# A change to a kernel

A Trainium2 kernel in raw Bass. Each change is traced through the code before it is run; then its result is given, and at the end why.

## The inputs

From the reference program:

~~~python
kernel_name = 'mk_adj_resnorm_d2_adj_r2_55b89d'
~~~

The reference program's inputs, by name, type and shape:

~~~text
x: float32 [8, 1024, 384]
adj: float32 [8, 1024, 1024]
L0_gnn_wq: float32 [384, 384]
L0_gnn_bq: float32 [384]
L0_gnn_wk: float32 [384, 384]
L0_gnn_bk: float32 [384]
L0_gnn_wv: float32 [384, 384]
L0_gnn_bv: float32 [384]
L0_gnn_wo: float32 [384, 384]
L0_gnn_bo: float32 [384]
L0_gnn_w1: float32 [384, 1536]
L0_gnn_b1: float32 [1536]
L0_gnn_w2: float32 [1536, 384]
L0_gnn_b2: float32 [384]
L0_gnn_alpha1: float32 [384]
L0_gnn_gamma1: float32 [384]
L0_gnn_alpha2: float32 [384]
L0_gnn_gamma2: float32 [384]
L1_gnn_Wq: float32 [384, 384]
L1_gnn_bq: float32 [384]
L1_gnn_Wk: float32 [384, 384]
L1_gnn_bk: float32 [384]
L1_gnn_Wv: float32 [384, 384]
L1_gnn_bv: float32 [384]
L1_gnn_beta: float32 []
~~~

## The kernel

This version passes the check below. Parts that the changes do not touch are left out, as marked.

~~~python
from contextlib import ExitStack
import concourse.bass as bass
from concourse import mybir
F32 = mybir.dt.float32
F32R = mybir.dt.float32r
ALU = mybir.AluOpType
ACT = mybir.ActivationFunctionType
P = 128
B, N, D = 8, 1024, 384
FF = 1536
QT = N // P
KT = D // P
CH = 512
NC = N // CH
TPC = CH // P
FT = FF // P
HEADS = (8, 12)
HD = (D // HEADS[0], D // HEADS[1])
GROUP = (2, 4)
VCOL = (64, 32)
RMS_EPS, LN_EPS = 1e-6, 1e-5
MASKED = -9e15
BIG = 3.0e38
STEPS = [QT * h for h in HEADS]
STEP0 = [0, STEPS[0]]
NSTEP = sum(STEPS)
GROUPS = [STEPS[l] // GROUP[l] for l in (0, 1)]
GROUP0 = [0, GROUPS[0]]
NGROUP = sum(GROUPS)
QK = 2 * KT
UNITS = ([("x", k, 0) for k in range(KT)] + [("qk", u, 0) for u in range(2)] + [("v", t, 0) for t in range(2)]
         + [("x", k, 1) for k in range(KT)] + [("v", 2, 0)] + [("qk", u, 1) for u in range(2)]
         + [("qk", 2, 0), ("qk", 2, 1), ("v", TPC - 1, 0)] + [("qk", u, c) for u in range(3, QK) for c in range(NC)]
         + [("v", t, 1) for t in range(TPC, QT)])
PROJ = len(UNITS)
SPLIT = PROJ - QT
VLATE = PROJ - TPC
LATE = (4, 3)
PE_LATE = ({-3: (0, 1), -1: (2, 3)}, {-3: (1,), -2: (2, 3)})
DVE_LATE = ({-2: (0, 1), -1: (2,), 0: (3,)}, {-3: (1,), -2: (2, 3)})
NEXT = KT + 2
TR = 2 * NC * KT
HU = NC * FT
LAST = 4
HIDDEN_AHEAD = 3
YS = HU - LAST - 1
ROOTS = 4 * QT
AHEAD = 3
TS = AHEAD + 1
PTS = 8
AS = 2
ADJ_USES = QT // AS
NORM_STEPS = (6, 10, 14)
NORM_LAST = (7, 8, 9)
def done(kind, i, c):
    return UNITS.index((kind, i, c)) + 1
def splits_through(n):
    return sum(kind != "v" for kind, _, _ in UNITS[0:n + 1])
def bank_of(l, n):
    if n >= VLATE - 2 * l:
        return (7, 4, 5, 6, 4, 7)[n - VLATE + 2] if l == 1 else (6, 4, 5, 7)[n - VLATE]
    return ((7, 4, 5, 6, 0, 1, 2, 3) if l == 1 else (2, 3, 0, 1, 4, 5, 6, 7))[n % 8]
def last_in_bank(l, n, bank):
    return max((m for m in range(n) if bank_of(l, m) == bank), default=None)
def head_tile(h):
    return h // (P // HD[1])
EXTRA = HEADS[0] - 2
TAIL = 64 - HD[0]
def pair_col(is_k, part, pair):
    return ((2 * is_k + part) * HEADS[0] // 2 + pair) * N
def stack_col(is_k, h):
    return (is_k * HEADS[1] + h) * N
STACK_ROWS = (((0, 0), (1, 32)), ((0, 0), (1, 64)))
SHIFTED_TO = (64, 32)
HELPED = (5, 12)
COPIES = ([(u, 1, (0, 1)) for u in range(QK)],
          [(u, c, (part,)) for c in range(NC) for part in range(2) for u in range(2)]
          + [(u, 1, (part,)) for u in range(2, QK) for part in range(2)])
BIASES = 2 * 4 + 2 + 2
def halved(layer, m):
    return layer == 1 and m == 0
def stack_dmas(layer, m, is_k):
    moves = []
    for c in range(NC if halved(layer, m) else 1):
        if layer == 0:
            for half in range(2):
                for part in range(2):
                    moves.append((64 * half + HD[0], TAIL, part, pair_col(is_k, part, HEADS[0] // 2 - 1),
                                  64 * half + TAIL * m, c))
        else:
            for j in range(P // HD[1]):
                for part, row in STACK_ROWS[is_k]:
                    moves.append((j * HD[1], HD[1], part, stack_col(is_k, m * (P // HD[1]) + j), row, c))
    return [move + (int((i + 1) * HELPED[0] // HELPED[1] > i * HELPED[0] // HELPED[1]),) for i, move in enumerate(moves)]
def stack_sem(layer, m, is_k):
    return 2 if (layer, m, is_k) == (1, KT - 1, 1) else is_k
def staged(layer, m, s, queue):
    tiles = [(l, i) for l in range(layer + 1) for i in range(KT if l < layer else m + 1)]
    return 16 * sum(d[-1] == queue for l, i in tiles for w in range(2) if stack_sem(l, i, w) == s
                    for d in stack_dmas(l, i, w))
def gnn_kernel(nc, x, adj, wq0, bq0, wk0, bk0, wv0, bv0, wo, bo, w1, b1, w2, b2, al1, ga1, al2, ga2,
               wq1, bq1, wk1, bk1, wv1, bv1, beta, out):
    with ExitStack() as ctx:
        def sb(name, shape, dt=F32, at=ctx):
            return at.enter_context(nc.sbuf_tensor(name, shape, dt))
        def sem(name):
            return ctx.enter_context(nc.semaphore(name))
        def dram(name, shape):
            return nc.dram_tensor(name, shape, F32, kind="Internal").ap()
        d_qk = dram("split_qk", [2, KT, 2, P, 2 * KT * P])
        d_v = dram("split_v", [2, P, 2 * KT * D])
        d_o = dram("split_o", [P, 2 * KT * D])
        d_ff = dram("split_ff", [FT, P, 2 * 2 * KT * P])
        X = sb("X", [P, QT, D])
        O = sb("O", [P, QT, D])
        V = sb("V", [P, QT, D])
# ... lines 117 to 126 left out
        OT = sb("OT", [P, 2, P])
# ... lines 128 to 134 left out
        arena = sb("arena", [P, 24 * N], F32R)
# ... lines 136 to 138 left out
        wv = sb("wv", [P, 2, KT, D], F32R, proj)
# ... lines 140 to 142 left out
        PT = sb("PT", [P, PTS, QT, P], at=attn)
        T = sb("T", [P, TS, N], at=attn)
        sb("below_wqk", [P, P + P], at=attn)
        maskt = sb("maskt", [P, N], at=attn)
        A = sb("A", [P, AS, N], at=attn)
# ... lines 148 to 156 left out
        ps = ctx.enter_context(nc.psum_tensor("ps", [P, 8, CH], F32))
        def f32(ap):
            return ap.bitcast(F32)
# ... lines 160 to 174 left out
        x_in = [sem(f"x_in{t}") for t in range(QT)]
        wqk_in = [sem(f"wqk_in{i}") for i in range(4)]
        wv_in = sem("wv_in")
        proj_ready = sem("proj_ready")
        proj_hi = sem("proj_hi")
        proj_done = sem("proj_done")
        stacked = [[sem(f"stacked_{w}_{e}") for w in ("q", "k", "last")] for e in ("sync", "gpsimd")]
        shifted = [sem("shifted_q"), sem("shifted_k")]
        adj_in = [sem(f"adj_in{i}") for i in range(AS)]
        mask_step = sem("mask_step")
        mask_ready = sem("mask_ready")
        scores_ready = sem("scores_ready")
        sum_ready = sem("sum_ready")
# ... lines 188 to 227 left out
        def rows(w):
            return w.rearrange("(k p) n -> p k n", p=P)
        PIECES = []
# ... lines 231 to 241 left out
        PW = 2 * KT * D
        EARLY = 3
        LATER = [6, *range(7, len(PIECES)), 3, 4, 5]
        IN_START = 2
        def split_at():
            return arena[:, 16 * N + KT * D:16 * N + KT * D + PW]
        def third_unit(i):
            return arena[:, 20 * N + i * 2 * KT * P:20 * N + (i + 1) * 2 * KT * P]
        def raw_at(i):
            return raw[i] if i < EARLY else R0[:]
        def split_view(i, part):
            s = split_at()
            kind = PIECES[i][3]
            if kind == "cols":
                return s.rearrange("p (m h k c) -> p h k m c", m=KT, h=2, k=KT)[:, part]
            if kind == "rows":
                return s.rearrange("p (h k n) -> p h k n", h=2, k=KT)[:, part]
            return s.rearrange("p (f h n) -> p h f n", f=KT, h=2)[:, part]
        def raw_view(i):
            v = raw_at(i)
            if PIECES[i][3] == "cols":
                return v.rearrange("p (k m c) -> p k m c", k=KT, m=KT)
            return v.rearrange("p (k n) -> p k n", k=KT)
# ... lines 265 to 278 left out
        def piece_outs(i):
            return len(PIECES[i][2])
        EARLY_OUT = 16 * sum(piece_outs(i) for i in range(EARLY))
        def later_out_through(k):
            return 16 * sum(piece_outs(i) for i in LATER[0:k + 1])
        def stack(is_k, h):
            c = stack_col(is_k, h)
            return arena[0:96, c:c + N]
        def half_rows(is_k, part, h):
            r, c = 64 * (h % 2), pair_col(is_k, part, h // 2)
            return arena[r:r + HD[0], c:c + N]
        def v_cols(layer, h):
            return slice(h * HD[layer], (h + 1) * HD[layer])
        def last_of_group(layer, s):
            return s < STEPS[layer] and s % GROUP[layer] == GROUP[layer] - 1
        def wait_alone(eng, sem_, value):
            eng.wait_ge(sem_, value)
            eng.sem_inc(waits_passed, 1)
        def unit_weights(sp, l, u):
            sp.dma_start(f32(wqk[:, u % 4, :]), d_qk[l, u // 2, u % 2]).then_inc(wqk_in[u % 4], 16)
        def first_weights(sp, l, units):
            for u in units:
                if u < 2:
                    unit_weights(sp, l, u)
            sp.dma_start(f32(wv[:]).rearrange("p h k n -> p (h k n)"), d_v[l]).then_inc(wv_in, 16)
            for u in units:
                if u >= 2:
                    unit_weights(sp, l, u)
        def store_and_next(sp, b, t):
            sp.wait_ge(x_free, b * QT + t + 1)
            nb = (b + 1) % B
            sp.dma_start(X[:, t, :], x[nb, t * P:(t + 1) * P, :]).then_inc(x_in[t], 16)
            sp.wait_ge(out_ready, b * QT + t + 1)
            sp.dma_start(out[b, t * P:(t + 1) * P, :], O[:, t, :]).then_inc(out_done[t], 16)
        def copy_stacks(eng, b, l, u, chunk, parts, mine):
            m, is_k = u // 2, u % 2
            cols = slice(chunk * CH, (chunk + 1) * CH) if halved(l, m) else slice(0, N)
            n = done("qk", u, chunk)
            if parts == (0,):
                wait_alone(eng, proj_hi, b * 2 * SPLIT + l * SPLIT + splits_through(n - 1))
            else:
                wait_alone(eng, proj_done, b * 2 * PROJ + l * PROJ + n)
            for row, n, part, col, at, c, queue in stack_dmas(l, m, is_k):
                if queue == mine and part in parts and (c == chunk or not halved(l, m)):
                    eng.dma_start(f32(arena[at:at + n, col + cols.start:col + cols.stop]),
                                  f32(staging(l, u, part)[row:row + n, cols])
                                  ).then_inc(stacked[queue][stack_sem(l, m, is_k)], 16)
        def shift_unit(copy, u):
            is_k, at = u % 2, SHIFTED_TO[u % 2]
            for j in range(P // HD[1]):
                col = stack_col(is_k, u // 2 * (P // HD[1]) + j)
                mm = copy(arena[at:at + HD[1], col:col + N], f32(staging(1, u, 0)[j * HD[1]:(j + 1) * HD[1], :]))
            mm.then_inc(shifted[is_k], 1)
        def wait_stacks(eng, b, l, m, is_k):
            for s in (is_k,) if stack_sem(l, m, is_k) == is_k else (is_k, 2):
                for queue in range(2):
                    eng.wait_ge(stacked[queue][s], b * staged(1, KT - 1, s, queue) + staged(l, m, s, queue))
        def o_space(i):
            return O[:].rearrange("p t n -> p (t n)")[:, i * N:(i + 1) * N]
        def staging(l, u, part):
            if l != 1:
                return arena[:, pair_col(u % 2, part, u // 2):pair_col(u % 2, part, u // 2) + N]
            if u != QK - 1:
                return stg[:, u % 2, part, :]
            return o_space(2 * part).bitcast(F32R)
        def adj_rows(l, t):
            return o_space(1) if l == 1 and t == 0 else A[:, (t + 1 - l) % AS, :]
        def t_slot(l, s):
            if l == 0:
                return T0[:, s % TS, :]
            return PT[:, 2 + s, :, :].rearrange("p k q -> p (k q)") if s < 2 else T[:, s % TS, :]
        def pt_slot(i):
            return (i + PTS // 2) % PTS
        def acts_b(l, i):
            return i % 4 == 1 if l == 1 else i % 2 == 1
        def scores_at(l, i):
            ahead = ((3,), (3, 4), (), (3,))[i % 4] if l == 1 else (AHEAD,)
            return [i + a for a in ahead if i + a < STEPS[l]]
        def exps_at(l, i):
            ahead = ((2,), (2, 3), (), (2,))[i % 4] if l == 1 and i >= 0 else (2,)
            return [i + a for a in ahead if i + a < STEPS[l]]
        def products_at(l, i):
            g = (i - l) // GROUP[l] - 1
            return g if (i - l) % GROUP[l] == 0 and 0 <= g < GROUPS[l] else None
        def t_bank(i, part):
            return 4 + (2 * i + part) % 3
        def pt_half(l, i, part):
            dst, src = PT[:, pt_slot(i), :, :], ps[:, t_bank(i, part), :]
            if l == 0:
                return dst[:, :, part * 64:part * 64 + 64], src.rearrange("p (k q) -> p k q", k=QT)
            return dst[:, part * 4:part * 4 + 4, :], src.rearrange("p (k q) -> p k q", k=4)
        def evacs_b(l, i, by):
            return sum(acts_b(l, j) == by for j in range(i))
        def wait_evac_b(eng, b, l, i, by):
            count = sum(evacs_b(l_, STEPS[l_], by) for l_ in (0, 1))
            eng.wait_ge(pt_evacB[by], b * count + l * evacs_b(0, STEPS[0], by) + evacs_b(l, i, by))
        def copied_at(l, i):
            G = GROUP[l]
            return i // G - 1 if G < i < STEPS[l] + G and i % G == G - 1 else None
        def scaled_at(l, i):
            return copied_at(l, i - l)
        def rms(link, b, idx, t, gain):
            nc.vector.wait_ge(rms_ready, b * 2 * QT + idx + 1)
            link(nc.vector.scalar_tensor_tensor(out=O[:, t, :], in0=O[:, t, :], scalar=stat[:, t, 2:3], in1=gain,
                                                op0=ALU.mult, op1=ALU.mult))
        def row_stats(src, t):
            nc.vector.bn_stats(stat[:, t, 4:10], src).then_inc(stats_step, 1)
        def row_variance(b, idx, t):
            wait_alone(nc.vector, stats_step, b * 2 * QT + idx + 1)
            nc.vector.bn_aggr(stat[:, t, 10:12], stat[:, t, 4:10]).then_inc(var_ready, 1)
        def norms_at(i):
            tiles = [(t, NORM_LAST if t == QT - 1 else NORM_STEPS) for t in range(QT)]
            return [(t, part) for t, after in tiles for part in range(3) if i == (t + 1) * HEADS[1] - 1 + after[part]]
        def layer_norm(b, src, dst, idx, t):
            nc.vector.wait_ge(ln_ready, b * 2 * QT + idx + 1)
            return nc.vector.tensor_scalar(dst, src, stat[:, t, 10:11], stat[:, t, 12:13], ALU.subtract, ALU.mult)
        def inverse_root(pool, b, n, src, eps, dst):
            nc.gpsimd.tensor_tensor(src, src, eps, ALU.add).then_inc(root_step, 1)
            pool.wait_ge(root_step, b * ROOTS + n)
            return nc.gpsimd.tensor_tensor(dst, src, powc, ALU.pow)
        def lo_tr(dve, b, k):
            c, kt = k % (NC * KT) // KT, k % KT
            dve.wait_ge(tr_hi, b * TR + k + 1)
            dve.tensor_tensor(xT1[:, c, 1, kt, :], ps[:, tr_bank(k), :], f32(xT1[:, c, 0, kt, :]), ALU.subtract
                              ).then_inc(tr_lo, 1)
        def tail_sum(dve, b, t):
            dve.wait_ge(pre2_ready, b * QT + t + 1)
            dve.wait_ge(y_rows, b * QT + t + 1)
            dve.tensor_tensor(O[:, t, :], ps[:, t % TPC, 0:D], O[:, t, :], ALU.add).then_inc(res_ready, 1)
        def tail_norms(dve, b, link, t):
            rms(link, b, QT + t, t, al2_b)
            dve.wait_ge(pool_step, b * QT + t + 1)
            link(dve.tensor_tensor(O[:, t, :], O[:, t, :], X[:, t, :], ALU.add))
            row_stats(O[:, t, :], t)
            row_variance(b, t, t)
        def tail_end(dve, b, t):
            layer_norm(b, O[:, t, :], X[:, t, :], t, t).then_inc(x_ready, 1)
        def lo_unit(dve, b, l, n):
            kind, i, c = UNITS[n]
            src, sl = ps[:, bank_of(l, n), :], slice(c * CH, (c + 1) * CH)
            if kind == "v":
                dve.wait_ge(proj_ready, b * 2 * PROJ + l * PROJ + n + 1)
                dve.tensor_tensor(V[:, i, :], src[:, 0:D], bvb[:, l, :], ALU.add).then_inc(proj_done, 1)
                return
            splits = sum(kind_ != "v" for kind_, _, _ in UNITS[0:n + 1])
            dve.wait_ge(proj_hi, b * 2 * SPLIT + l * SPLIT + splits)
            if kind == "x":
                dve.tensor_tensor(xT[:, 1, i, sl], src, f32(xT[:, 0, i, sl]), ALU.subtract).then_inc(proj_done, 1)
            else:
                m, is_k = i // 2, i % 2
                if (l, i, c) == (1, QK - 1, 0):
                    dve.wait_ge(mask_ready, b * QT + 1)
                dve.scalar_tensor_tensor(
                    out=staging(l, i, 1)[:, sl], in0=src, scalar=bqk[:, l % 2, is_k, m:m + 1],
                    in1=f32(staging(l, i, 0)[:, sl]), op0=ALU.add, op1=ALU.subtract).then_inc(proj_done, 1)
        def feed_forward(b, link):
            dve = nc.vector
# ... lines 436 to 438 left out
            def x1(t):
                rms(link, b, t, t, al1_b)
                dve.tensor_tensor(O[:, t, :], O[:, t, :], ga1_b, ALU.add).then_inc(x1_ready, 1)
# ... lines 442 to 475 left out
        def tr_bank(k):
            if k < NC * KT:
                return k
            return (7, 0, 1)[k % KT] if k < NC * KT + KT else 7
        def ao_bank(t):
            return (6 + t) % 8
        def transposed_unit(pe, k):
            c, kt = k % (NC * KT) // KT, k % KT
            for j in range(TPC):
                mm = pe.transpose(ps[:, tr_bank(k), j * P:(j + 1) * P], O[:, c * TPC + j, kt * P:(kt + 1) * P], ident[:])
            mm.then_inc(tr_ready, 1)
        block = ctx.enter_context(nc.Block())
        @block.sync
        def _(sp):
# ... lines 490 to 493 left out
            for i in range(EARLY):
                sp.wait_ge(w_lo, i + 1)
                if i == 2:
                    sp.dma_start(d_v[0], f32(wv[:]).rearrange("p h k n -> p (h k n)")).then_inc(split_out, 16)
                else:
                    for m in range(KT):
                        src = wqk[:, 2 * m + i, :] if m < 2 else third_unit(i)
                        sp.dma_start(d_qk[0, m, i], f32(src)).then_inc(split_out, 16)
            with nc.Fori(0, B, engines=[sp.engine], hint_back_edge=True) as b:
                for l in (0, 1):
                    if l == 1:
                        wait_alone(sp, later_out, later_out_through(len(LATER) - 1))
                        sp.wait_ge(ao_ready, b * QT + QT)
                        first_weights(sp, l, range(4))
                        sp.wait_ge(x_ready, b * QT + QT)
                        sp.dma_start(adj_rows(l, 0), adj[b, 0:P, :]).then_inc(adj_in[0], 16)
                    for u, c, parts in COPIES[l]:
                        copy_stacks(sp, b, l, u, c, parts, 0)
                        if u + 4 < QK and c == 1 and 1 in parts:
                            if l == 0:
                                wait_alone(sp, split_out, EARLY_OUT)
                            sp.wait_ge(proj_ready, b * 2 * PROJ + l * PROJ + done("qk", u, 1))
                            unit_weights(sp, l, u + 4)
                        if u == 3 and 1 in parts:
                            sp.dma_start(adj_rows(l, l), adj[b, l * P:(l + 1) * P, :]).then_inc(adj_in[l], 16)
                    for t in range(1 + l, QT):
                        if t >= AS:
                            sp.wait_ge(sum_ready, b * NSTEP + STEP0[l] + (t - AS + 1) * HEADS[l])
                        sp.dma_start(adj_rows(l, t), adj[b, t * P:(t + 1) * P, :]).then_inc(adj_in[t % AS], 16)
                        if l == 1 and t >= 3:
                            store_and_next(sp, b, t - 3)
                    if l == 0:
                        wait_alone(sp, later_out, later_out_through(0))
                        sp.wait_ge(sum_ready, b * NSTEP + STEPS[0])
                        sp.dma_start(f32(wos[:]).rearrange("p h k n -> p (h k n)"), d_o).then_inc(wo_in, 16)
                        wait_alone(sp, later_out, later_out_through(len(LATER) - 1))
                        sp.wait_ge(scores_ready, b * NSTEP + STEPS[0])
                        for f in range(FT):
                            w = 2 * half
                            sp.dma_start(f32(arena[:, f * w:(f + 1) * w]), d_ff[f]).then_inc(ff_in[f], 16)
                    else:
                        store_and_next(sp, b, QT - 3)
                        wait_alone(sp, mask_ready, b * QT + QT)
                        wait_alone(sp, sum_ready, b * NSTEP + NSTEP - HEADS[1])
                        for u in range(2):
                            unit_weights(sp, 0, u)
# ... lines 540 to 546 left out
            for i in range(4):
                sp.wait_ge(wqk_in[i], 16 * (2 * B * (2 if i < 2 else 1) + 1))
            sp.wait_ge(wv_in, 16 * (2 * B + 1))
            for t in range(QT):
                sp.wait_ge(x_in[t], 16 * (B + 1))
        @block.gpsimd
        def _(pool):
            nc.gpsimd.memset(ident[:], 0.0).then_inc(ident_zero, 1)
            pool.wait_ge(ident_zero, 1)
            nc.gpsimd.affine_select(out=ident[:], in_=ident[:], compare_op=ALU.not_equal, fill=1.0, base=0,
# ... lines 557 to 577 left out
            def step(ins):
                steps[0] += 1
                ins.then_inc(later_step, 1)
                wait_alone(pool, later_step, steps[0])
            def fetch(k):
                pool.dma_start(R0[:].rearrange("p (k n) -> p k n", k=KT), PIECES[LATER[k]][0]).then_inc(later_in, 16)
# ... lines 584 to 605 left out
            pool.wait_ge(bias_in, 16 * BIASES)
            nc.gpsimd.tensor_tensor(ga2_b, ga2_b, bo_b, ALU.subtract).then_inc(pconst_ready, 1)
            pool.wait_ge(pconst_ready, 4)
            pool.wait_ge(split_out, EARLY_OUT)
            def one_pass(b, first):
                for u, c, parts in COPIES[0]:
                    copy_stacks(pool, b, 0, u, c, parts, 1)
                for t in range(QT):
                    nc.gpsimd.tensor_tensor(X[:, t, :], X[:, t, :], bo_b, ALU.add).then_inc(xbo_ready, 1)
                if first:
                    for k in range(IN_START, len(LATER)):
# ... lines 617 to 621 left out
                for t in range(QT):
                    nc.gpsimd.tensor_tensor(X[:, t, :], X[:, t, :], ga2_b, ALU.add).then_inc(pool_step, 1)
                for t in range(QT):
                    pool.wait_ge(tr_ready, b * TR + NC * KT + (t // TPC + 1) * KT)
                    nc.gpsimd.tensor_tensor(O[:, t, :], O[:, t, :], b2_b, ALU.add).then_inc(pre2_ready, 1)
                n = QT
                for c in range(NC):
# ... lines 629 to 633 left out
                        n += 1
                        pool.wait_ge(var_ready, b * 2 * QT + t + 1)
                        inverse_root(pool, b, n, stat[:, t, 11:12], epsl, stat[:, t, 12:13]).then_inc(ln_ready, 1)
                def mask(t):
                    rows_, m = adj_rows(1, t), maskt[:]
                    if t == 1:
                        pool.wait_ge(proj_ready, b * 2 * PROJ + PROJ + done("qk", QK - 1, 1))
                    pool.wait_ge(mask_ready, b * QT + t)
                    wait_alone(pool, adj_in[t % AS], b * 32 * ADJ_USES + 16 * (ADJ_USES + t // AS + 1))
                    nc.gpsimd.tensor_scalar(m, rows_, 0.0, MASKED, ALU.is_le, ALU.mult).then_inc(mask_step, 1)
                    wait_alone(pool, mask_step, b * 2 * (QT - 1) + 2 * t - 1)
                    nc.gpsimd.tensor_scalar(rows_, rows_, betac[:, 0:1], None, ALU.mult).then_inc(mask_step, 1)
                    pool.wait_ge(mask_step, b * 2 * (QT - 1) + 2 * t)
                    nc.gpsimd.tensor_tensor(rows_, rows_, m, ALU.add).then_inc(mask_ready, 1)
                for u, c, parts in COPIES[1]:
                    copy_stacks(pool, b, 1, u, c, parts, 1)
                for t in range(1, QT + 2):
                    if t < QT:
                        mask(t)
                    if t >= 2:
                        pool.wait_ge(norm_done, b * NGROUP + GROUP0[1] + (t - 1) * (HEADS[1] // GROUP[1]))
                        nc.gpsimd.tensor_tensor(O[:, t - 2, :], O[:, t - 2, :], X[:, t - 2, :], ALU.add).then_inc(x_free, 1)
                        pool.wait_ge(var_ready, b * 2 * QT + QT + t - 1)
                        inverse_root(pool, b, 3 * QT + t - 1, stat[:, t - 2, 11:12], epsl,
# ... lines 658 to 662 left out
        def _(act):
            scaled = 0
            for i in range(EARLY):
                act.wait_ge(raw_in[i], 16)
                if PIECES[i][1] is not None:
                    nc.scalar.mul(raw[i], raw[i], PIECES[i][1]).then_inc(w_scaled, 1)
                    scaled += 1
                    act.wait_ge(w_scaled, scaled)
                for dst, src in split_parts(i, 0):
                    mm = nc.scalar.copy(dst, src)
                mm.then_inc(w_hi, 1)
            act.wait_ge(bias_in, 16 * BIASES)
            for l in (0, 1):
                nc.scalar.mul(bqk[:, l, 0, :], bqk[:, l, 0, :], float(HD[l]) ** -0.5).then_inc(w_scaled, 1)
            act.wait_ge(w_scaled, scaled + 2)
            def hi_unit(b, l, n):
                kind, i, c = UNITS[n]
                if kind == "v":
                    return
                act.wait_ge(proj_ready, b * 2 * PROJ + l * PROJ + n + 1)
                src, sl = ps[:, bank_of(l, n), :], slice(c * CH, (c + 1) * CH)
                if kind == "x":
                    nc.scalar.copy(xT[:, 0, i, sl], src).then_inc(proj_hi, 1)
                else:
                    m, is_k = i // 2, i % 2
                    if l == 1 and c == 0 and 0 < i // 2 and i != QK - 1:
                        wait_stacks(act, b, l, m - 1, is_k)
                        act.wait_ge(shifted[is_k], b * KT + m)
                    nc.scalar.activation(staging(l, i, 0)[:, sl], src, ACT.Identity,
                                         bias=bqk[:, l % 2, is_k, m:m + 1]).then_inc(proj_hi, 1)
                    if l == 1 and c == 1 and not is_k:
                        act.wait_ge(proj_hi, b * 2 * SPLIT + l * SPLIT + splits_through(n))
                        shift_unit(nc.scalar.copy, i)
            for n in range(NEXT):
                hi_unit(0, 0, n)
            def hi_tr(b, k):
                act.wait_ge(tr_ready, b * TR + k + 1)
                nc.scalar.copy(xT1[:, k % (NC * KT) // KT, 0, k % KT, :], ps[:, tr_bank(k), :]).then_inc(tr_hi, 1)
            with nc.Fori(0, B, engines=[act.engine], hint_back_edge=True) as b:
                for l in (0, 1):
# ... lines 703 to 705 left out
                    for i in range(-2, n + GROUP[l] + 2):
                        g = copied_at(l, i)
                        if g is not None:
                            act.wait_ge(pv_ready, b * NGROUP + GROUP0[l] + g + 1)
                            if g >= 2:
                                act.wait_ge(ob_ready, b * NGROUP + GROUP0[l] + g - 1)
                            nc.scalar.copy(OT[:, g % 2, :], ps[:, 7, 0:P]).then_inc(ot_evac, 1)
                        if i == n:
# ... lines 714 to 720 left out
                        if 0 <= i < n:
                            act.wait_ge(pt_ready, b * 2 * NSTEP + 2 * (STEP0[l] + i) + 1)
                            if i >= PTS:
                                act.wait_ge(pv_ready, b * NGROUP + GROUP0[l] + (i - PTS) // GROUP[l] + 1)
                            if l == 1 and i == PTS // 2:
                                for q in range(2):
                                    wait_stacks(act, b, l, KT - 1, q)
                            nc.scalar.copy(*pt_half(l, i, 0)).then_inc(pt_evacA, 1)
                            if acts_b(l, i):
                                act.wait_ge(pt_ready, b * 2 * NSTEP + 2 * (STEP0[l] + i) + 2)
                                nc.scalar.copy(*pt_half(l, i, 1)).then_inc(pt_evacB[1], 1)
                        for s in exps_at(l, i):
                            t, h = s // HEADS[l], s % HEADS[l]
                            act.wait_ge(sum_ready, b * NSTEP + STEP0[l] + s + 1)
                            nc.scalar.activation(t_slot(l, s), t_slot(l, s), ACT.Exp, bias=nmax[:, t, h:h + 1],
                                                 scale=-1.0, accum_out=rsum[:, t, h:h + 1]).then_inc(exp_ready, 1)
                    if l == 0:
                        def square(idx, t):
                            act.wait_ge(res_ready, b * 2 * QT + idx + 1)
                            if idx >= 1:
                                act.wait_ge(sq_ready, b * 2 * QT + idx)
                            nc.scalar.activation(sq, O[:, t, :], ACT.Square, scale=float(D) ** -0.5,
                                                 accum_out=stat[:, t, 0:1]).then_inc(sq_ready, 1)
# ... lines 744 to 750 left out
                        for k in range(HU):
# ... lines 752 to 754 left out
                            if k >= 2:
                                act.wait_ge(h_lo, b * HU + k - 1)
                            nc.scalar.activation(hs[:, k % 2, :], bank, ACT.Silu, bias=b1c[:, f:f + 1]).then_inc(silu_ready, 1)
                            if k >= LAST:
                                if k - LAST == FT - 1:
                                    act.wait_ge(y_rows, b * QT + TPC)
                                else:
                                    act.wait_ge(y_step, b * YS + k - LAST + 1 - (k - LAST >= FT))
                            nc.scalar.activation(hT[:, k % LAST, 0, :], bank, ACT.Silu, bias=b1c[:, f:f + 1]).then_inc(h_hi, 1)
                            if 2 <= k < 2 + KT:
# ... lines 765 to 772 left out
        def _(dve):
# ... lines 774 to 784 left out
            LINKS = QT * 3 + 1
            with nc.Fori(0, B, engines=[dve.engine], hint_back_edge=True) as b:
                chain = [0]
                def link(ins):
                    chain[0] += 1
                    ins.then_inc(dve_step, 1)
                    dve.wait_ge(dve_step, b * LINKS + chain[0])
                for l in (0, 1):
                    for n in range(KT if l else NEXT, PROJ - LATE[l]):
                        lo_unit(dve, b, l, n)
                        if l == 1 and UNITS[n][0] == "qk" and UNITS[n][2] == 1:
                            if UNITS[n][1] % 2:
                                dve.wait_ge(proj_hi, b * 2 * SPLIT + l * SPLIT + splits_through(n))
                                shift_unit(dve.tensor_copy, UNITS[n][1])
                        if l == 1 and n == PROJ - QT:
                            dve.wait_ge(adj_in[0], b * 32 * ADJ_USES + 16 * (ADJ_USES + 1))
                            link(dve.tensor_scalar(o_space(2), adj_rows(1, 0), 0.0, MASKED, ALU.is_le, ALU.mult))
                            dve.scalar_tensor_tensor(out=adj_rows(1, 0), in0=adj_rows(1, 0), scalar=betac[:, 0:1],
                                                     in1=o_space(2), op0=ALU.mult, op1=ALU.add).then_inc(mask_ready, 1)
                    n = STEPS[l]
                    G, hd, vc = GROUP[l], HD[l], VCOL[l]
                    for i in range(-AHEAD, n + 1 + max(G, NORM_LAST[-1])):
# ... lines 807 to 816 left out
                        for s in scores_at(l, i):
# ... lines 818 to 820 left out
                                    dve.wait_ge(mask_ready, b * QT + t + 1)
                                else:
                                    dve.wait_ge(adj_in[t % AS], b * 32 * ADJ_USES + 16 * (t // AS + 1))
                            if s >= TS:
                                dve.wait_ge(pt_ready, b * 2 * NSTEP + 2 * (STEP0[l] + s - TS) + 2)
                            if l == 1 and s == 0:
                                wait_stacks(dve, b, 1, 1, 1)
                            wait_alone(dve, scores_ready, b * NSTEP + STEP0[l] + s + 1)
                            nc.vector.tensor_tensor_reduce(
                                t_slot(l, s).rearrange("p (a n) -> p a n", a=2), ps[:, 2 * (s % 2):2 * (s % 2) + 2, :],
                                adj_rows(l, t).rearrange("p (a n) -> p a n", a=2), -1.0, BIG, ALU.add, ALU.min,
                                nmax[:, t, h:h + 1]).then_inc(sum_ready, 1)
                        for v in DVE_LATE[l].get(i, ()):
# ... lines 834 to 849 left out
                        if last >= 0 and last_of_group(l, last):
                            g = last // G
                            t, h0 = g * G // HEADS[l], g * G % HEADS[l]
                            dve.wait_ge(exp_ready, b * NSTEP + STEP0[l] + last + 1)
                            nc.vector.reciprocal(rsum[:, t, h0:h0 + G], rsum[:, t, h0:h0 + G]).then_inc(recip_ready, 1)
                        if l == 1 and i in (n + 3, n + 5):
# ... lines 856 to 869 left out
        def _(pe):
            pe.wait_ge(consts_ready, 1)
            def split_product(dst, a_hi, a_lo, b_hi, b_lo, first, last):
                pe.matmul(dst, a_hi, b_hi, start=first, stop=False)
                pe.matmul(dst, a_hi, b_lo, start=False, stop=False)
                return pe.matmul(dst, a_lo, b_hi, start=False, stop=last)
            def project(b, l, n):
                kind, i, c = UNITS[n]
                at = bank_of(l, n)
                bank = ps[:, at, :]
                before = last_in_bank(l, n, at)
                if before is not None:
                    pe.wait_ge(proj_done, b * 2 * PROJ + l * PROJ + before + 1)
                elif l == 1:
                    if 1 <= n <= 3:
                        pe.wait_ge(h_hi, b * HU + HU - 3 + n)
                    elif at < 4:
                        pe.wait_ge(res_ready, b * 2 * QT + QT + TPC + at + 1)
                if kind == "x":
                    for j in range(TPC):
                        t = c * TPC + j
                        if i == 0:
                            if l != 1:
                                pe.wait_ge(x_in[t], b * 16 + 16 + l // 2 * 16)
                            else:
                                pe.wait_ge(x_ready, b * QT + t + 1)
                        mm = pe.transpose(bank[:, j * P:(j + 1) * P], X[:, t, i * P:(i + 1) * P], ident[:])
                elif kind == "qk":
                    if c == 0:
                        per = (2 if i % 4 < 2 else 1)
                        pe.wait_ge(wqk_in[i % 4], b * 32 * per + l * 16 * per + 16 * (i // 4 + 1))
                    if i == 0:
                        pe.wait_ge(proj_done, b * 2 * PROJ + l * PROJ + done("x", KT - 1, c))
                    w = wqk[:, i % 4, :].rearrange("p (h k c) -> p h k c", h=2, k=KT)
                    sl = slice(c * CH, (c + 1) * CH)
                    for k in range(KT):
                        mm = split_product(bank, w[:, 0, k, :], w[:, 1, k, :], xT[:, 0, k, sl], xT[:, 1, k, sl],
                                           k == 0, k == KT - 1)
                else:
                    if i == 0:
                        pe.wait_ge(wv_in, b * 32 + l * 16 + 16)
                    sl = slice(i * P, (i + 1) * P)
                    for k in range(KT):
                        mm = split_product(bank[:, 0:D], xT[:, 0, k, sl], xT[:, 1, k, sl], wv[:, 0, k, :], wv[:, 1, k, :],
                                           k == 0, k == KT - 1)
                mm.then_inc(proj_ready, 1)
            def head_scores(b, s):
                t, h = s // HEADS[1], s % HEADS[1]
                if s >= 2:
                    pe.wait_ge(sum_ready, b * NSTEP + STEP0[1] + s - 1)
                if t == 0 and h * HD[1] % P == 0:
                    for q in range(2):
                        wait_stacks(pe, b, 1, head_tile(h), q)
                    for q in range(2):
                        pe.wait_ge(shifted[q], b * KT + head_tile(h) + 1)
                for c in range(NC):
                    sl = slice(c * CH, (c + 1) * CH)
# ... lines 927 to 929 left out
            def pair_scores(b, s, c):
                t, h = s // HEADS[0], s % HEADS[0]
                if c == 0:
                    if s >= 2:
                        pe.wait_ge(sum_ready, b * NSTEP + s)
                    if t == 0 and h < EXTRA:
                        pe.wait_ge(proj_done, b * 2 * PROJ + done("qk", h + 1, 1))
                    elif t == 0:
                        for q in range(2):
                            wait_stacks(pe, b, 0, KT - 1, q)
                sl = slice(c * CH, (c + 1) * CH)
                for p, (qp, kp) in enumerate(((0, 0), (1, 0), (0, 1))):
                    for j in range(2):
# ... lines 943 to 946 left out
            def turn_rows(b, g, j):
                at = slice(64 * j, 64 * j + 64)
                if j == 0:
                    wait_alone(pe, ot_evac, b * NGROUP + g + 1)
                else:
                    wait_alone(pe, ob_half, b * GROUPS[0] + g + 1)
                pe.transpose(ps[:, 7, at], OT[at, g % 2, :], ident[at, at]).then_inc((ob_half, ob_ready)[j], 1)
            def turn_step(b, i):
                for part in range(2):
                    if 2 * i + part < 3:
                        pe.wait_ge(proj_done, b * 2 * PROJ + 1 + last_in_bank(0, PROJ, t_bank(i, part)))
                if i >= 2:
                    wait_evac_b(pe, b, 0, i - 1, acts_b(0, i - 2))
# ... lines 960 to 1042 left out
                    def last_banks_read():
                        pe.wait_ge(norm_done, b * NGROUP + GROUP0[l] + GROUPS[l])
# ... lines 1045 to 1080 left out
                        def result(k, tiles):
                            c, f = k // FT, k % FT
                            w = arena[:, f * 2 * half + half:(f + 1) * 2 * half].rearrange("p (h n) -> p h n", h=2)
                            for j in tiles:
                                if c > 0 and f == 0:
                                    pe.wait_ge(res_ready, b * 2 * QT + QT + (c - 1) * TPC + j + 1)
                                sl = slice(j * P, (j + 1) * P)
                                mm = split_product(ps[:, j, 0:D], hT[:, k % LAST, 0, sl], hT[:, k % LAST, 1, sl],
                                                   w[:, 0, :], w[:, 1, :], f == 0, f == FT - 1)
                                if f == FT - 1:
                                    mm.then_inc(y_rows, 1)
                            return mm
# ... lines 1093 to 1115 left out
_INS = ['x', 'adj'] + ['L0_gnn_' + n for n in _L0] + ['L1_gnn_' + n for n in _L1]
def kernel(**inputs):
# ... lines 1118 to 1123 left out
    for name in _INS:
# ... lines 1125 to 1128 left out
        args.append(nc.dram_tensor(f"in_{name}", a.shape, _mybir.dt.from_np(a.dtype), kind="ExternalInput").ap())
    o = nc.dram_tensor("out_0", (B, N, D), _mybir.dt.float32, kind="ExternalOutput").ap()
# ... lines 1131 to 1134 left out
~~~

## The check

Each version is built for the chip and then run in the instruction-level simulator with its race detector on. The run must end, and the outputs must be finite and agree with the reference within bounds. A version can fail by a data race, a semaphore race, a deadlock, NaN or inf, wrong values, a read of memory that it has not written, or a refusal by the build. The simulator fills memory that was never written with NaN and refuses most reads of bytes that still belong to an earlier tile.

## Change 1, to the kernel above

~~~diff
--- before.py
+++ after.py
@@ -28,11 +28,16 @@
 GROUP0 = [0, GROUPS[0]]
 NGROUP = sum(GROUPS)
 QK = 2 * KT
-UNITS = ([("x", k, 0) for k in range(KT)] + [("qk", u, 0) for u in range(2)] + [("v", t, 0) for t in range(2)]
+FIRST_UNITS = [("x", k, 0) for k in range(KT)] + [("qk", u, 0) for u in range(2)]
+UNITS = (FIRST_UNITS + [("v", t, 0) for t in range(2)]
          + [("x", k, 1) for k in range(KT)] + [("v", 2, 0)] + [("qk", u, 1) for u in range(2)]
          + [("qk", 2, 0), ("qk", 2, 1), ("v", TPC - 1, 0)] + [("qk", u, c) for u in range(3, QK) for c in range(NC)]
+         + [("v", t, 1) for t in range(TPC, QT)],
+         FIRST_UNITS + [("x", k, 1) for k in range(KT)] + [("qk", u, 0) for u in (2, 3)]
+         + [("qk", u, 1) for u in (0, 1)] + [("v", 0, 0), ("qk", 2, 1), ("qk", 3, 1), ("v", 1, 0)]
+         + [("qk", 4, 0), ("qk", 4, 1), ("v", 2, 0), ("qk", 5, 0), ("v", 3, 0), ("qk", 5, 1)]
          + [("v", t, 1) for t in range(TPC, QT)])
-PROJ = len(UNITS)
+PROJ = len(UNITS[0])
 SPLIT = PROJ - QT
 VLATE = PROJ - TPC
 LATE = (4, 3)
@@ -52,10 +57,10 @@
 ADJ_USES = QT // AS
 NORM_STEPS = (6, 10, 14)
 NORM_LAST = (7, 8, 9)
-def done(kind, i, c):
-    return UNITS.index((kind, i, c)) + 1
-def splits_through(n):
-    return sum(kind != "v" for kind, _, _ in UNITS[0:n + 1])
+def done(l, kind, i, c):
+    return UNITS[l].index((kind, i, c)) + 1
+def splits_through(l, n):
+    return sum(kind != "v" for kind, _, _ in UNITS[l % 2][0:n + 1])
 def bank_of(l, n):
     if n >= VLATE - 2 * l:
         return (7, 4, 5, 6, 4, 7)[n - VLATE + 2] if l == 1 else (6, 4, 5, 7)[n - VLATE]
@@ -72,13 +77,13 @@
     return (is_k * HEADS[1] + h) * N
 STACK_ROWS = (((0, 0), (1, 32)), ((0, 0), (1, 64)))
 SHIFTED_TO = (64, 32)
-HELPED = (5, 12)
+HELPED = ((1, 4), (5, 12))
 COPIES = ([(u, 1, (0, 1)) for u in range(QK)],
-          [(u, c, (part,)) for c in range(NC) for part in range(2) for u in range(2)]
-          + [(u, 1, (part,)) for u in range(2, QK) for part in range(2)])
+          [(u, c, (part,)) for c in range(NC) for m in range(2) for part in range(2) for u in (2 * m, 2 * m + 1)]
+          + [(u, 1, (part,)) for u in range(4, QK) for part in range(2)])
 BIASES = 2 * 4 + 2 + 2
 def halved(layer, m):
-    return layer == 1 and m == 0
+    return layer == 1 and m <= 1
 def stack_dmas(layer, m, is_k):
     moves = []
     for c in range(NC if halved(layer, m) else 1):
@@ -91,8 +96,11 @@
             for j in range(P // HD[1]):
                 for part, row in STACK_ROWS[is_k]:
                     moves.append((j * HD[1], HD[1], part, stack_col(is_k, m * (P // HD[1]) + j), row, c))
-    return [move + (int((i + 1) * HELPED[0] // HELPED[1] > i * HELPED[0] // HELPED[1]),) for i, move in enumerate(moves)]
+    a, b = HELPED[not halved(layer, m)]
+    return [move + (int((i + 1) * a // b > i * a // b),) for i, move in enumerate(moves)]
 def stack_sem(layer, m, is_k):
+    if (layer, m) == (1, 1):
+        return 3 + is_k
     return 2 if (layer, m, is_k) == (1, KT - 1, 1) else is_k
 def staged(layer, m, s, queue):
     tiles = [(l, i) for l in range(layer + 1) for i in range(KT if l < layer else m + 1)]
@@ -178,7 +186,7 @@
         proj_ready = sem("proj_ready")
         proj_hi = sem("proj_hi")
         proj_done = sem("proj_done")
-        stacked = [[sem(f"stacked_{w}_{e}") for w in ("q", "k", "last")] for e in ("sync", "gpsimd")]
+        stacked = [[sem(f"stacked_{w}_{e}") for w in ("q", "k", "last", "mid_q", "mid_k")] for e in ("sync", "gpsimd")]
         shifted = [sem("shifted_q"), sem("shifted_k")]
         adj_in = [sem(f"adj_in{i}") for i in range(AS)]
         mask_step = sem("mask_step")
@@ -313,9 +321,13 @@
         def copy_stacks(eng, b, l, u, chunk, parts, mine):
             m, is_k = u // 2, u % 2
             cols = slice(chunk * CH, (chunk + 1) * CH) if halved(l, m) else slice(0, N)
-            n = done("qk", u, chunk)
+            n = done(l, "qk", u, chunk)
+            if l == 1 and m == KT - 1 and parts == (0,):
+                for queue in range(2):
+                    wait_alone(eng, stacked[queue][3 + is_k], b * staged(1, KT - 1, 3 + is_k, queue) + staged(1, 1, 3 + is_k, queue))
+                wait_alone(eng, shifted[is_k], b * KT + 2)
             if parts == (0,):
-                wait_alone(eng, proj_hi, b * 2 * SPLIT + l * SPLIT + splits_through(n - 1))
+                wait_alone(eng, proj_hi, b * 2 * SPLIT + l * SPLIT + splits_through(l, n - 1))
             else:
                 wait_alone(eng, proj_done, b * 2 * PROJ + l * PROJ + n)
             for row, n, part, col, at, c, queue in stack_dmas(l, m, is_k):
@@ -330,7 +342,8 @@
                 mm = copy(arena[at:at + HD[1], col:col + N], f32(staging(1, u, 0)[j * HD[1]:(j + 1) * HD[1], :]))
             mm.then_inc(shifted[is_k], 1)
         def wait_stacks(eng, b, l, m, is_k):
-            for s in (is_k,) if stack_sem(l, m, is_k) == is_k else (is_k, 2):
+            s_ = stack_sem(l, m, is_k)
+            for s in (is_k, 2) if s_ == 2 else (s_,):
                 for queue in range(2):
                     eng.wait_ge(stacked[queue][s], b * staged(1, KT - 1, s, queue) + staged(l, m, s, queue))
         def o_space(i):
@@ -338,6 +351,9 @@
         def staging(l, u, part):
             if l != 1:
                 return arena[:, pair_col(u % 2, part, u // 2):pair_col(u % 2, part, u // 2) + N]
+            if u // 2 == 1:
+                c = stack_col(u % 2, HEADS[1] - 2 + part)
+                return arena[:, c:c + N]
             if u != QK - 1:
                 return stg[:, u % 2, part, :]
             return o_space(2 * part).bitcast(F32R)
@@ -414,13 +430,13 @@
         def tail_end(dve, b, t):
             layer_norm(b, O[:, t, :], X[:, t, :], t, t).then_inc(x_ready, 1)
         def lo_unit(dve, b, l, n):
-            kind, i, c = UNITS[n]
+            kind, i, c = UNITS[l % 2][n]
             src, sl = ps[:, bank_of(l, n), :], slice(c * CH, (c + 1) * CH)
             if kind == "v":
                 dve.wait_ge(proj_ready, b * 2 * PROJ + l * PROJ + n + 1)
                 dve.tensor_tensor(V[:, i, :], src[:, 0:D], bvb[:, l, :], ALU.add).then_inc(proj_done, 1)
                 return
-            splits = sum(kind_ != "v" for kind_, _, _ in UNITS[0:n + 1])
+            splits = splits_through(l, n)
             dve.wait_ge(proj_hi, b * 2 * SPLIT + l * SPLIT + splits)
             if kind == "x":
                 dve.tensor_tensor(xT[:, 1, i, sl], src, f32(xT[:, 0, i, sl]), ALU.subtract).then_inc(proj_done, 1)
@@ -504,7 +520,9 @@
                     if l == 1:
                         wait_alone(sp, later_out, later_out_through(len(LATER) - 1))
                         sp.wait_ge(ao_ready, b * QT + QT)
-                        first_weights(sp, l, range(4))
+                        for u in range(4):
+                            unit_weights(sp, l, u)
+                        sp.dma_start(f32(wv[:]).rearrange("p h k n -> p (h k n)"), d_v[l]).then_inc(wv_in, 16)
                         sp.wait_ge(x_ready, b * QT + QT)
                         sp.dma_start(adj_rows(l, 0), adj[b, 0:P, :]).then_inc(adj_in[0], 16)
                     for u, c, parts in COPIES[l]:
@@ -512,9 +530,9 @@
                         if u + 4 < QK and c == 1 and 1 in parts:
                             if l == 0:
                                 wait_alone(sp, split_out, EARLY_OUT)
-                            sp.wait_ge(proj_ready, b * 2 * PROJ + l * PROJ + done("qk", u, 1))
+                            sp.wait_ge(proj_ready, b * 2 * PROJ + l * PROJ + done(l, "qk", u, 1))
                             unit_weights(sp, l, u + 4)
-                        if u == 3 and 1 in parts:
+                        if u == 3 and c == NC - 1 and 1 in parts:
                             sp.dma_start(adj_rows(l, l), adj[b, l * P:(l + 1) * P, :]).then_inc(adj_in[l], 16)
                     for t in range(1 + l, QT):
                         if t >= AS:
@@ -637,7 +655,7 @@
                 def mask(t):
                     rows_, m = adj_rows(1, t), maskt[:]
                     if t == 1:
-                        pool.wait_ge(proj_ready, b * 2 * PROJ + PROJ + done("qk", QK - 1, 1))
+                        pool.wait_ge(proj_ready, b * 2 * PROJ + PROJ + done(1, "qk", QK - 1, 1))
                     pool.wait_ge(mask_ready, b * QT + t)
                     wait_alone(pool, adj_in[t % AS], b * 32 * ADJ_USES + 16 * (ADJ_USES + t // AS + 1))
                     nc.gpsimd.tensor_scalar(m, rows_, 0.0, MASKED, ALU.is_le, ALU.mult).then_inc(mask_step, 1)
@@ -676,7 +694,7 @@
                 nc.scalar.mul(bqk[:, l, 0, :], bqk[:, l, 0, :], float(HD[l]) ** -0.5).then_inc(w_scaled, 1)
             act.wait_ge(w_scaled, scaled + 2)
             def hi_unit(b, l, n):
-                kind, i, c = UNITS[n]
+                kind, i, c = UNITS[l % 2][n]
                 if kind == "v":
                     return
                 act.wait_ge(proj_ready, b * 2 * PROJ + l * PROJ + n + 1)
@@ -685,13 +703,16 @@
                     nc.scalar.copy(xT[:, 0, i, sl], src).then_inc(proj_hi, 1)
                 else:
                     m, is_k = i // 2, i % 2
-                    if l == 1 and c == 0 and 0 < i // 2 and i != QK - 1:
-                        wait_stacks(act, b, l, m - 1, is_k)
-                        act.wait_ge(shifted[is_k], b * KT + m)
+                    if l == 1 and c == 0 and i == QK - 2:
+                        wait_stacks(act, b, l, 0, is_k)
+                        act.wait_ge(shifted[is_k], b * KT + 1)
                     nc.scalar.activation(staging(l, i, 0)[:, sl], src, ACT.Identity,
                                          bias=bqk[:, l % 2, is_k, m:m + 1]).then_inc(proj_hi, 1)
                     if l == 1 and c == 1 and not is_k:
-                        act.wait_ge(proj_hi, b * 2 * SPLIT + l * SPLIT + splits_through(n))
+                        act.wait_ge(proj_hi, b * 2 * SPLIT + l * SPLIT + splits_through(l, n))
+                        if i == QK - 2:
+                            wait_stacks(act, b, l, 1, is_k)
+                            act.wait_ge(shifted[is_k], b * KT + 2)
                         shift_unit(nc.scalar.copy, i)
             for n in range(NEXT):
                 hi_unit(0, 0, n)
@@ -792,10 +813,13 @@
                 for l in (0, 1):
                     for n in range(KT if l else NEXT, PROJ - LATE[l]):
                         lo_unit(dve, b, l, n)
-                        if l == 1 and UNITS[n][0] == "qk" and UNITS[n][2] == 1:
-                            if UNITS[n][1] % 2:
-                                dve.wait_ge(proj_hi, b * 2 * SPLIT + l * SPLIT + splits_through(n))
-                                shift_unit(dve.tensor_copy, UNITS[n][1])
+                        if l == 1 and UNITS[1][n][0] == "qk" and UNITS[1][n][2] == 1:
+                            if UNITS[1][n][1] % 2:
+                                dve.wait_ge(proj_hi, b * 2 * SPLIT + l * SPLIT + splits_through(l, n))
+                                if UNITS[1][n][1] == QK - 1:
+                                    wait_stacks(dve, b, 1, 1, 1)
+                                    dve.wait_ge(shifted[1], b * KT + 2)
+                                shift_unit(dve.tensor_copy, UNITS[1][n][1])
                         if l == 1 and n == PROJ - QT:
                             dve.wait_ge(adj_in[0], b * 32 * ADJ_USES + 16 * (ADJ_USES + 1))
                             link(dve.tensor_scalar(o_space(2), adj_rows(1, 0), 0.0, MASKED, ALU.is_le, ALU.mult))
@@ -824,7 +848,7 @@
                             if s >= TS:
                                 dve.wait_ge(pt_ready, b * 2 * NSTEP + 2 * (STEP0[l] + s - TS) + 2)
                             if l == 1 and s == 0:
-                                wait_stacks(dve, b, 1, 1, 1)
+                                wait_stacks(dve, b, 1, 0, 1)
                             wait_alone(dve, scores_ready, b * NSTEP + STEP0[l] + s + 1)
                             nc.vector.tensor_tensor_reduce(
                                 t_slot(l, s).rearrange("p (a n) -> p a n", a=2), ps[:, 2 * (s % 2):2 * (s % 2) + 2, :],
@@ -874,7 +898,7 @@
                 pe.matmul(dst, a_hi, b_lo, start=False, stop=False)
                 return pe.matmul(dst, a_lo, b_hi, start=False, stop=last)
             def project(b, l, n):
-                kind, i, c = UNITS[n]
+                kind, i, c = UNITS[l % 2][n]
                 at = bank_of(l, n)
                 bank = ps[:, at, :]
                 before = last_in_bank(l, n, at)
@@ -899,7 +923,7 @@
                         per = (2 if i % 4 < 2 else 1)
                         pe.wait_ge(wqk_in[i % 4], b * 32 * per + l * 16 * per + 16 * (i // 4 + 1))
                     if i == 0:
-                        pe.wait_ge(proj_done, b * 2 * PROJ + l * PROJ + done("x", KT - 1, c))
+                        pe.wait_ge(proj_done, b * 2 * PROJ + l * PROJ + done(l % 2, "x", KT - 1, c))
                     w = wqk[:, i % 4, :].rearrange("p (h k c) -> p h k c", h=2, k=KT)
                     sl = slice(c * CH, (c + 1) * CH)
                     for k in range(KT):
@@ -933,7 +957,7 @@
                     if s >= 2:
                         pe.wait_ge(sum_ready, b * NSTEP + s)
                     if t == 0 and h < EXTRA:
-                        pe.wait_ge(proj_done, b * 2 * PROJ + done("qk", h + 1, 1))
+                        pe.wait_ge(proj_done, b * 2 * PROJ + done(0, "qk", h + 1, 1))
                     elif t == 0:
                         for q in range(2):
                             wait_stacks(pe, b, 0, KT - 1, q)
~~~

### Trace

1. The hunks in order:
- `UNITS` becomes two lists, one per layer. `PROJ` comes from list 0. `done` and `splits_through` take a layer.
- `HELPED` becomes two ratios. `COPIES[1]` interleaves m 0 and 1 per chunk, and `halved` covers m = 1.
- `stack_sem` sends (1,1) to indices 3 and 4. Four semaphores are added.
- `copy_stacks` gains waits for m = 2, and `wait_stacks` picks its indices anew.
- `staging` for layer 1, m = 1 moves from `stg` to arena columns of heads 10 and 11.
- SP loads all four `wqk` slots before `wv`. The adj row 1 load gains `c == NC - 1`.
- ACT keeps a reuse wait only for unit 4, with waits before its shift. DVE gets the same before unit 5's shift.
- DVE's wait at s = 0 becomes (1,0,1). The other hunks are renames.

2. Lengths. List 0 is 5+2+3+1+2+3+6+4 = 26. List 1 is 5+3+2+2+4+6+4 = 26. Each holds 18 non-v units, so `SPLIT` = 18 fits both. Layer 1 order: 0-2 x c0; 3 qk0,0; 4 qk1,0; 5-7 x c1; 8 qk2,0; 9 qk3,0; 10 qk0,1; 11 qk1,1; 12 v0; 13 qk2,1; 14 qk3,1; 15 v1; 16 qk4,0; 17 qk4,1; 18 v2; 19 qk5,0; 20 v3; 21 qk5,1; 22-25 v4-v7. The late units keep their indices. Layer index 2 (prefetch) is reduced by `l % 2`.

3. Do operands arrive before the PE uses them? qk0 c1 (n=10) waits `done(1,"x",2,1)` = 8. qk2 c0 reads only xT c0, awaited at n=3. `wqk_in[2]` and `[3]` are awaited at c == 0, and SP now issues them before `wv`. v0 is the first v, so the `i == 0` wait on `wv_in` still precedes every v. Closed.

4. PSUM banks. n=4..7 take banks 0..3, each with its `res_ready` wait. n=8 takes bank 7 after n=0; n=16 takes 7 after 8. n=20 takes 7 after 16, n=21 takes 4 after 17, n=24 takes 4 after 21. All use `proj_done`, which the DVE increments in unit order. Scores begin in banks 0 and 1, last used by n=12 and 13; n=21 waits for 18's evacuation, which covers them. Closed.

5. Is the new staging area free? For u=2 it is arena columns 10N and 11N, for u=3 22N and 23N. FF weights occupy 12 blocks of 2*half = 1536 columns, so 10N..12N lies inside them, read by the PE in `result`. The first new write is ACT's `hi_unit` at n=8, after `proj_ready` 9. n=5 (`i == 0`, c=1) waits `x_ready` for tiles 4-7, which needs every last-chunk result. n=8 follows n=5, and the Trainium skill says matmuls start and complete in program order, so all FF reads precede the write. DVE's part 1 follows `proj_hi`. This closes because x c1 now precedes qk2.

6. Do the DMAs into columns 0..7 and 12..19 still follow FF? SP enters `COPIES[1]` after `sp.wait_ge(x_ready, b * QT + QT)`. Pool enters after its loop of `var_ready` waits over the tiles. Both come after the results.

7. Chunk and queue counts. For halved units there are 4*2*2 = 16 moves; ratio (1,4) sends i = 3, 7, 11, 15 to Pool, all part 1. Thus SP has 12 DMAs (192) and Pool 4 (64) per m and is_k. `staged` counts the same list through `stack_sem`. Each (c, part) appears once in `COPIES[1]`, so the totals are reached. Pool issues none for part 0 but waits harmlessly.

8. Can m = 2 overwrite m = 1's staging too early? Heads 10 and 11 are destinations of m = 2. `copy_stacks` waits, at parts (0,), for both queues of index 3+is_k and `shifted[is_k]` at `b * KT + 2`. Parts (1,) come later on the same engines. ACT's shift of unit 4 waits `wait_stacks(act, b, l, 1, is_k)` and `shifted` 2; DVE's for unit 5 does likewise. DVE's lo reads of column 10 precede `proj_done`, which part 1's DMAs awaited. Writers to columns 10, 11, 22 and 23 are all covered. m = 0 and m = 1 target heads 0..7, which do not overlap the staging.

9. `stg` reuse. `stg[0]` serves u=0 then u=4; ACT waits stacks (1,0,0) and `shifted[0]` 1 at n=16, and DVE's half follows `proj_hi`. `stg[1]` serves only u=1, so DVE's wait (1,0,1) at s=0 matches whatever T slots overlay it. DVE's own shift of u=1 is earlier and feeds `shifted[1]`, awaited by the PE before scores. u=5 remains in O; part 1 still waits `mask_ready`, set at DVE n=18, before n=19. Closed.

10. Could a wait be met by the wrong increments? Index 0 receives (1,0,0) and (1,2,0). Unit 4's DMAs need ACT's `proj_hi` for n=17, after ACT's wait for the (1,0,0) total at n=16. Index 1 gets only (1,0,1) in layer 1, since (1,2,1) uses index 2. The mid indices have one group per batch and are awaited at its full total. The Trainium skill says a DMA has landed only at the full 16 and that DMAs in flight sharing a semaphore can fill each other's counts; here every wait is for all DMAs outstanding on it.

11. Deadlock. SP passes c0 m1 (n=9), then c1 m0 (n=10, 11), loads weights 4 and 5, then c1 m1 (n=13, 14). PE needs weights 4 at n=16. ACT at n=16 needs c1 m0; at n=17, c1 m1. Pool's waits come in the same order. DVE at n=18 needs adj row 0, issued before `COPIES`. At n=21 it needs c1 m1 of u3, which needs `proj_done` 15. No wait points forward.

12. Adj row 1 goes to A slot 1. Without `c == NC - 1` it would be issued at (3,0) too; with it there is one DMA, after `proj_done` 15. By then qk2,1 (13) and qk3,1 (14) are finished, so slots `wqk` 2 and 3 are idle if A overlays them. Pool's `maskt` still waits for qk5,1.

13. Left out: the PE, ACT and DVE call lists around feed_forward and the rest of `head_scores`. Units 0-2 are identical in both orders, and later units carry their own waits.

14. No fault found. The riskiest access is ACT's n=8 write into arena column 10N over FF weights, closed by n=5's `pe.wait_ge(x_ready, b * QT + t + 1)`. Next is m = 2's DMA into that staging, closed by the added mid and `shifted` waits. The forecast is a pass.

Verdict before the run: it passes the check (chance of passing: 86 in 100).

### Result

The version passed the check.

## Why change 1 passed

A near version failed with a semaphore race:

~~~text
SemaphoreRace: Activation (I-14205) waits for semaphore $135 stacked_q_gpsimd >= 112, which can be met by Pool (I-952) (incremented it to 64), Pool (I-953) (incremented it to 80), Pool (I-964) (incremented it to 96), Pool (I-965) (incremented it to 112) and also by Pool (I-976) (incremented it to 128), Pool (I-977) (incremented it to 144), Pool (I-988) (incremented it to 160), Pool (I-989) (incremented it to 176): on hardware the wait may pass after either.
~~~

From that version to this one:

~~~diff
--- before.py
+++ after.py
@@ -100,4 +100,6 @@
     return [move + (int((i + 1) * a // b > i * a // b),) for i, move in enumerate(moves)]
 def stack_sem(layer, m, is_k):
+    if (layer, m) == (1, 1):
+        return 3 + is_k
     return 2 if (layer, m, is_k) == (1, KT - 1, 1) else is_k
 def staged(layer, m, s, queue):
@@ -185,5 +187,5 @@
         proj_hi = sem("proj_hi")
         proj_done = sem("proj_done")
-        stacked = [[sem(f"stacked_{w}_{e}") for w in ("q", "k", "last")] for e in ("sync", "gpsimd")]
+        stacked = [[sem(f"stacked_{w}_{e}") for w in ("q", "k", "last", "mid_q", "mid_k")] for e in ("sync", "gpsimd")]
         shifted = [sem("shifted_q"), sem("shifted_k")]
         adj_in = [sem(f"adj_in{i}") for i in range(AS)]
@@ -323,5 +325,5 @@
             if l == 1 and m == KT - 1 and parts == (0,):
                 for queue in range(2):
-                    wait_alone(eng, stacked[queue][is_k], b * staged(1, KT - 1, is_k, queue) + staged(1, 1, is_k, queue))
+                    wait_alone(eng, stacked[queue][3 + is_k], b * staged(1, KT - 1, 3 + is_k, queue) + staged(1, 1, 3 + is_k, queue))
                 wait_alone(eng, shifted[is_k], b * KT + 2)
             if parts == (0,):
@@ -341,5 +343,6 @@
             mm.then_inc(shifted[is_k], 1)
         def wait_stacks(eng, b, l, m, is_k):
-            for s in (is_k,) if stack_sem(l, m, is_k) == is_k else (is_k, 2):
+            s_ = stack_sem(l, m, is_k)
+            for s in (is_k, 2) if s_ == 2 else (s_,):
                 for queue in range(2):
                     eng.wait_ge(stacked[queue][s], b * staged(1, KT - 1, s, queue) + staged(l, m, s, queue))
~~~

The riskiest place is reuse of the stack semaphores. `COPIES[1]` now issues copies in the order chunk 0 of m = 0, chunk 0 of m = 1, chunk 1 of m = 0, chunk 1 of m = 1. A count shared by both m would no longer tell which copies landed.

The near version shows it. On the Pool queue, layer 0 contributes 3 × 16 = 48, and (1,0,0) contributes 4 × 16 = 64, so `wait_stacks(act, b, l, 0, is_k)` waits for 112. The message lists eight Pool increments, to 64 through 176, that can meet that wait. By issue order, the ones reaching 96 and 112 (I-964, I-965) are likely chunk 0 of m = 1, so the wait could pass before the second half of m = 0 had left `stg`, which unit 4 then overwrites.

The line `return 3 + is_k` moves m = 1 to its own semaphores, with `mid_q` and `mid_k` added. Now only m = 0 raises index 0 between 48 and 112. The m = 2 increments come later, since unit 4's activation follows that wait. The m = 2 copies and shifts wait on the mid semaphores before overwriting m = 1's staging. The deciding rule: where DMAs raise one semaphore, a DMA increment that a wait does not count must be ordered after the wait or after the increments that it counts, or else, as the message says, the wait can be met by either set; the Trainium skill likewise warns about DMAs in flight sharing a semaphore.

On a chip. No chip run of this version is shown, and a pass in the simulator leaves that open.

The trace in hindsight. The forecast was right. Step 10 decided it, with step 8 covering the reuse of heads 10 and 11.

Step 10 is false in "every wait is for all DMAs outstanding on it": the PE's wait for head tile 0 asks Pool's index 0 for 112 while (1,2,0), three more DMAs up to 160, may be in flight. It is safe because those start only after ACT's wait for 112. Step 10 also leaves out layer 0's 48 on that index.

Step 4 is false in "n=21 waits for 18's evacuation": the count is 18, the unit is n=17. Step 5 is false in "x c1 now precedes qk2" as far as "now" goes: x c1 already preceded qk2 in the old list, so the order it relies on is not new.

Steps 4 and 13 lean on left-out PE order, and step 6 on a partly printed Pool loop. The pass settles these doubts for the simulator only.

To carry over. When copies of two groups are interleaved by chunk, recount each completion semaphore in the new issue order, and check that each increment a wait does not count is ordered after that wait or after the increments that it counts.
